# Gated delta-rule attention followed by a top-two mixture-of-experts feed-forward layer

A Trainium2 kernel in raw Bass, and a series of changes to it. Each change is traced through the code, then its result is given.

The kernel normalises each of 16 batches of 512 rows ahead of its heads and runs the 128 heads through 130 steps, in which the pool, scalar, vector and tensor engines all follow the loop nest of `supersteps`. Each `step` handles up to three heads at once: part A projects and convolves head `i`, part B builds the inverse for head `i - 1` over seven doubling levels, and part C applies the recurrent state to head `i - 2`. Matmul results live in eight PSUM banks, and the scalar and vector engines copy or combine them into SBUF buffers, many of which alternate by the parity `p`. Counting semaphores order every hand-over, with targets computed from `i`, `iB` and `iC`; `after` drops a target that is a Python integer of 0 or less. When part B of the last head is done, `lx` is reloaded with the expert weights; after the last head each batch goes through `ffn_block`, and the sync engine stores the result.

## The inputs

The reference program's inputs, by name, type and shape:

~~~text
L0_attn_x: float32 [16, 512, 256]
L0_attn_Wq: float32 [1024, 256]
L0_attn_Wk: float32 [1024, 256]
L0_attn_Wv: float32 [1024, 256]
L0_attn_wq_conv: float32 [1024, 1, 4]
L0_attn_wk_conv: float32 [1024, 1, 4]
L0_attn_wv_conv: float32 [1024, 1, 4]
L0_attn_Wfa: float32 [128, 256]
L0_attn_Wfb: float32 [1024, 128]
L0_attn_Wb: float32 [8, 256]
L0_attn_Wga: float32 [128, 256]
L0_attn_Wgb: float32 [1024, 128]
L0_attn_A_log: float32 [8]
L0_attn_dt_bias: float32 [8, 128]
L0_attn_o_norm_w: float32 [128]
L0_attn_Wo: float32 [256, 1024]
L0_ffn_gate_w: float32 [8, 256]
L0_ffn_wg: float32 [8, 128, 256]
L0_ffn_wu: float32 [8, 128, 256]
L0_ffn_wd: float32 [8, 256, 128]
L0_ffn_sg: float32 [128, 256]
L0_ffn_su: float32 [128, 256]
L0_ffn_sd: float32 [256, 128]
~~~

## The kernel

This version passes the check below. Parts that the changes do not touch are left out, as marked.

~~~python
from contextlib import ExitStack
import concourse.bass as bass
from concourse import mybir
ALU = mybir.AluOpType
ACT = mybir.ActivationFunctionType
F32 = mybir.dt.float32
U32 = mybir.dt.uint32
AX_X = mybir.AxisListType.X
P = 128
BATCH, SEQ, HID = 16, 512, 256
HEADS, TAPS = 8, 4
EXPERTS = 8
KT = HID // P
NCH = SEQ // P
HALF = P // 2
LEVELS = 7
NHEAD = BATCH * HEADS
EPS_QK, EPS_NORM, EPS_LN = 1e-6, 1e-5, 1e-5
QKV = 0
FB = QKV + KT * 3 * P
GB = FB + P
CONV = GB + P
DT = CONV + 3 * TAPS
ALOG = DT + 1
PAR = ALOG + 1
TOT_AT = [None]
# ... lines 27 to 30 left out
TOT_LEN = _at
def halves(ap, h):
    return ap.rearrange("p (m two h) -> p m two h", two=2, h=h)
def after(eng, sem, value):
    if isinstance(value, int) and value <= 0:
        return
    eng.wait_ge(sem, value)
def delta_moe(nc, x, params, wfa, wga, wb, wo, onw, gate_w, ffn_w, out):
    with ExitStack() as ctx:
        def sb(name, shape, dt=F32):
            return ctx.enter_context(nc.sbuf_tensor(name, shape, dt))
        def sem(name):
            return ctx.enter_context(nc.semaphore(name))
        bank = [ctx.enter_context(nc.psum_tensor(f"bank{n}", [P, 512], F32)) for n in range(8)]
        b_q, b_k, b_v, b_lvl, b_x, b_y, b_s, b_o = bank
        xall = sb("xall", [P, BATCH * NCH * HID])
        par = [sb(f"par{p}", [P, PAR]) for p in range(2)]
        wo_sb = sb("wo_sb", [P, HEADS * HID])
        onw_sb = sb("onw_sb", [P, 1])
        wfa_sb = sb("wfa_sb", [P, KT * P])
        wga_sb = sb("wga_sb", [P, KT * P])
        wb_sb = sb("wb_sb", [P, KT * HEADS])
        gw_sb = sb("gw_sb", [P, KT * EXPERTS])
        ident4 = sb("ident4", [P, SEQ])
# ... lines 55 to 64 left out
        gaT = sb("gaT", [P, SEQ])
        bexp = sb("bexp", [P, NCH * HEADS])
        beta = sb("beta", [P, HEADS * NCH])
        y3 = [sb(f"y{n}", [P, SEQ]) for n in "qkv"]
        q = [sb(f"q{p}", [P, SEQ]) for p in range(2)]
# ... lines 70 to 88 left out
        LT = [lx[:, l * SEQ:(l + 1) * SEQ] for l in range(LEVELS)]
        XS = [lx[:, (LEVELS + l) * SEQ:(LEVELS + l + 1) * SEQ] for l in range(LEVELS)]
        T = sb("T", [P, SEQ])
        TT = [sb(f"TT{p}", [P, SEQ]) for p in range(2)]
        AT = [sb(f"AT{p}", [P, SEQ]) for p in range(2)]
        kT = [sb(f"kT{p}", [P, 3 * P]) for p in range(2)]
        vs = [sb(f"vs{p}", [P, SEQ]) for p in range(2)]
        R = sb("R", [P, P])
        W = sb("W", [P, P])
        S = [sb(f"S{p}", [P, P]) for p in range(2)]
# ... lines 99 to 103 left out
        ogT = sb("ogT", [P, SEQ])
        names = """pool_go dve_go sp_go x_in w_in consts ident_ok zero_ok wo_ok par_in0 par_in1 amp_ok
        bn_st bn_mv bn_var bn_rs xn_ok xnT_mm xt_ev fa_mm ga_mm be_mm fa_ev ga_ev be_ev be_one beta_ok
        q_mm k_mm v_mm f_mm g_mm tap0 dtap conv_done silu_done sq_done qk_prod
        fabs e_done f_read w_done nr_done ln_done t1_done t2_done decay_done sg_done
        sums_mm tk_done raw_done rec_done sc_done lnk_done rinv_done tot_step tot_done
        kq_ready kl_ready kcopy lvl_mm lt_done qk_ev at_init t_init tt_init t_upd tt_upd
        x_mm x_ev y_mm vt_mm vt_ev kt_mm kt_ev
        ks_mm r_done z_mm w_ev su_mm s_ready o_mm osq z_done lnz_done nrm_done og_done
        ogt_mm ogt_ev out_mm x2_add
        mask_step f_w f_st f_mv f_var f_ln f_rs f_xn f_xT_mm f_xT_ev r_mm r_max r_sub r_exp r_sum r_rec r_sc
        r_gt r_eq r_eql r_any r_rank r_cw g2_mm u2_mm silu2 h2 d_mm acc stored""".split()
        s = {n: sem(n) for n in names}
        par_in = [s["par_in0"], s["par_in1"]]
        def chunk(t, n, w=P):
            return t[:, n * w:(n + 1) * w]
        def tot_view(p, level):
            return a[p][:, :] if level == 0 else tot[p][:, TOT_AT[level]:TOT_AT[level] + (SEQ >> level)]
        block = ctx.enter_context(nc.Block())
        def supersteps(eng, batch_stage, step):
            def pair(j, bt, bc, ha, hc, A=True, B=(True, True), C=(True, True)):
                for p in range(2):
                    step(2 * j + p, j, p, bt, bc, ha + p, hc + p, A, B[p], C[p])
            last = BATCH - 1
            batch_stage(0)
            pair(0, 0, 0, 0, 0, True, (False, True), (False, False))
            pair(1, 0, 0, 2, 0)
            with eng.Fori(2, HEADS // 2) as hp:
                pair(hp, 0, 0, hp * 2, hp * 2 - 2)
            with eng.Fori(1, BATCH) as b:
                batch_stage(b)
                pair(b * (HEADS // 2), b, b - 1, 0, HEADS - 2)
                with eng.Fori(1, HEADS // 2) as hp:
                    pair(b * (HEADS // 2) + hp, b, b, hp * 2, hp * 2 - 2)
            pair(NHEAD // 2, last, last, 0, HEADS - 2, False, (True, False), (True, True))
        @block.sync
        def _(sp):
            for src, dst in ((wfa, wfa_sb), (wga, wga_sb), (wb, wb_sb), (wo, wo_sb), (onw, onw_sb), (gate_w, gw_sb)):
                sp.dma_start(dst[:, :], src).then_inc(s["w_in"], 16)
            xt = x.rearrange("b (n p) d -> p (b n) d", p=P)
            for b in range(BATCH):
                sp.dma_start(xall[:, b * NCH * HID:(b + 1) * NCH * HID].rearrange("p (n d) -> p n d", d=HID),
                             xt[:, b * NCH:(b + 1) * NCH, :]).then_inc(s["x_in"], 16)
                if b == 0:
                    for p in range(2):
                        sp.dma_start(par[p][:, :], params[p]).then_inc(par_in[p], 16)
                sp.wait_ge(s["x_in"], 16 * (b + 1))
            def load(i, p, h):
                for done, value in (("g_mm", i - 1), ("conv_done", 3 * (i - 1)), ("f_read", i - 1), ("decay_done", i - 1)):
                    sp.wait_ge(s[done], value)
                    sp.sem_inc(s["sp_go"], 1)
                sp.dma_start(par[p][:, :], params[h]).then_inc(par_in[p], 16)
            with sp.Fori(1, HEADS // 2) as hp:
                for p in range(2):
                    load(2 * hp + p, p, 2 * hp + p)
            with sp.Fori(1, BATCH) as b:
                with sp.Fori(0, HEADS // 2) as hp:
                    for p in range(2):
                        load(b * HEADS + 2 * hp + p, p, 2 * hp + p)
            sp.wait_ge(s["x_mm"], LEVELS * NHEAD)
            sp.wait_ge(s["y_mm"], (LEVELS - 1) * NHEAD)
            sp.wait_ge(s["x_ev"], (LEVELS - 1) * NHEAD)
            sp.wait_ge(s["tt_upd"], LEVELS * NHEAD)
            sp.dma_start(lx[:, 0:(EXPERTS + 1) * 3 * HID], ffn_w).then_inc(s["f_w"], 16)
            ot = out.rearrange("b (n p) d -> p (b n) d", p=P)
            with sp.Fori(0, BATCH) as m:
                sp.wait_ge(s["acc"], (m + 1) * (EXPERTS + 1) * NCH)
                sp.sem_inc(s["sp_go"], 1)
                sp.dma_start(ot[:, bass.ds(m * NCH, NCH), :],
                             xall[:, bass.ds(m * (NCH * HID), NCH * HID)].rearrange("p (n d) -> p n d", d=HID)
                             ).then_inc(s["stored"], 16)
            sp.wait_ge(s["stored"], 16 * BATCH)
        @block.gpsimd
        def _(pool):
            pool.memset(ident4[:, :], 0.0).then_inc(s["mask_step"], 1)
            pool.wait_ge(s["mask_step"], 1)
            pool.affine_select(out=ident4[:, :].rearrange("p (n c) -> p n c", c=P),
                               in_=ident4[:, :].rearrange("p (n c) -> p n c", c=P), compare_op=ALU.not_equal,
                               fill=1.0, base=0, pattern=[[0, NCH], [-1, P]], channel_multiplier=1
                               ).then_inc(s["ident_ok"], 1)
            pool.memset(ones[:, :], 1.0).then_inc(s["consts"], 1)
            steps = 1
            for l in range(LEVELS):
# ... lines 187 to 196 left out
                pool.affine_select(out=mv4, in_=mv4, compare_op=ALU.is_ge, fill=0.0, base=h - 1,
                                   pattern=[[0, NCH], [2 * h, m], [0, h]], channel_multiplier=-1
                                   ).then_inc(s["consts"], 1)
            pool.memset(lower[:, :], 1.0).then_inc(s["mask_step"], 1)
            pool.wait_ge(s["mask_step"], steps + 1)
            lo = lower[:, :].rearrange("p (e f) -> p e f", f=EXPERTS)
            pool.affine_select(out=lo, in_=lo, compare_op=ALU.is_gt, fill=0.0, base=0,
                               pattern=[[1, EXPERTS], [-1, EXPERTS]], channel_multiplier=0).then_inc(s["consts"], 1)
            def step(i, j, p, bt, bc, ha, hc, A, B, C):
                iB, iC, pB = i - 1, i - 2, 1 - p
                def kl_update(l):
                    h = 1 << l
                    pool.wait_ge(s["lvl_mm"], LEVELS * iB + l + 1)
                    if l == 0:
                        after(pool, s["kt_mm"], iB)
                        src = halves(k[pB][:, :], h)[:, :, 0, :]
                        pool.wait_ge(s["silu_done"], 3 * iB + 2)
                    else:
                        pool.wait_ge(s["kl_ready"], LEVELS * iB + l)
                        if l == 1:
                            pool.wait_ge(s["kcopy"], iB + 1)
                        src = halves(kl[:, :], h)[:, :, 0, :]
                    totr = tot_view(pB, l).rearrange("p (m two) -> p m two", two=2)[:, :, 1:2]
                    pool.tensor_tensor(halves(kl[:, :], h)[:, :, 0, :], src,
                                       totr.broadcast_to([P, SEQ // (2 * h), h]), ALU.mult
                                       ).then_inc(s["kl_ready"], 1)
                if B:
                    after(pool, s["x_mm"], LEVELS * iB)
                    after(pool, s["t_upd"], (LEVELS - 1) * iB)
                    pool.sem_inc(s["pool_go"], 1)
                    pool.tensor_copy(T[:, :], ident4[:, :]).then_inc(s["t_init"], 1)
                    after(pool, s["z_mm"], NCH * (iB - 1))
                    pool.sem_inc(s["pool_go"], 1)
                    pool.tensor_copy(TT[pB][:, :], ident4[:, :]).then_inc(s["tt_init"], 1)
                    pool.wait_ge(s["tot_done"], iB + 1)
                    for l in range(4):
                        kl_update(l)
                if A:
                    pool.wait_ge(s["ln_done"], i + 1)
                    pool.tensor_tensor(e_sb[:, :], e_sb[:, :], w_sb[:, :], ALU.subtract).then_inc(s["t1_done"], 1)
                    pool.wait_ge(s["t1_done"], i + 1)
                    pool.wait_ge(s["f_read"], i + 1)
                    pool.tensor_tensor(e_sb[:, :], e_sb[:, :], m_sb[:, :], ALU.subtract).then_inc(s["t2_done"], 1)
                if B:
                    kl_update(4)
                    kl_update(5)
                if A:
                    pool.wait_ge(s["decay_done"], i + 1)
                    after(pool, s["s_ready"], 3 * (i - 1))
                    for l in range(1, LEVELS + 1):
                        if l > 1:
                            pool.wait_ge(s["tot_step"], (LEVELS - 1) * i + l - 1)
                        two = tot_view(p, l - 1).rearrange("p (m two) -> p m two", two=2)
                        pool.tensor_tensor(tot_view(p, l).unsqueeze(2), two[:, :, 0:1], two[:, :, 1:2], ALU.mult
                                           ).then_inc(s["tot_step" if l < LEVELS else "tot_done"], 1)
                    pool.wait_ge(s["silu_done"], 3 * i + 3)
                    pool.tensor_tensor(y3[2][:, :], q[p][:, :], k[p][:, :], ALU.mult).then_inc(s["qk_prod"], 1)
                if B:
                    kl_update(6)
            supersteps(pool, lambda bn: None, step)
        @block.scalar
        def _(act):
            def batch_stage(bn):
                act.wait_ge(s["bn_var"], bn + 1)
                act.activation(rstd[:, :], rstd[:, :], ACT.Ln).then_inc(s["bn_rs"], 1)
                act.wait_ge(s["bn_rs"], 2 * bn + 1)
                act.activation(rstd[:, :], rstd[:, :], ACT.Exp, scale=-0.5).then_inc(s["bn_rs"], 1)
                for t in range(KT):
                    act.wait_ge(s["xnT_mm"], KT * bn + t + 1)
                    act.activation(chunk(xT, t, SEQ), bank[t][:, :], ACT.Copy).then_inc(s["xt_ev"], 1)
                act.wait_ge(s["fa_mm"], bn + 1)
                act.activation(faT[:, :], b_v[:, :], ACT.Copy).then_inc(s["fa_ev"], 1)
                act.wait_ge(s["ga_mm"], bn + 1)
                act.activation(gaT[:, :], b_q[:, :], ACT.Copy).then_inc(s["ga_ev"], 1)
                act.wait_ge(s["be_mm"], bn + 1)
                after(act, s["beta_ok"], bn)
                act.activation(bexp[:, :], b_k[:, 0:NCH * HEADS], ACT.Exp, scale=-1.0).then_inc(s["be_ev"], 1)
            def step(i, j, p, bt, bc, ha, hc, A, B, C):
                iB, iC, pB = i - 1, i - 2, 1 - p
                def tap0(t, mm):
                    act.wait_ge(s[mm], i + 1)
                    if t == 0:
                        act.wait_ge(par_in[p], 16 * (j + 1))
                        after(act, s["sums_mm"], i)
                    at = CONV + t * TAPS + TAPS - 1
                    act.activation(y3[t][:, :], bank[t][:, :], ACT.Copy, scale=par[p][:, at:at + 1]
                                   ).then_inc(s["tap0"], 1)
                def x_evict(l):
                    h = 1 << l
                    act.wait_ge(s["x_mm"], LEVELS * iB + l + 1)
                    after(act, s["y_mm"], (LEVELS - 1) * iB - (LEVELS - 1) + l)
                    if l == 1:
                        act.wait_ge(s["zero_ok"], 1)
                    act.activation(halves(XS[l], h)[:, :, 0, :],
                                   b_x[:, 0:NCH * HALF].rearrange("p (m h) -> p m h", h=h), ACT.Copy
                                   ).then_inc(s["x_ev"], 1)
                def w_evict(n):
                    act.wait_ge(s["z_mm"], NCH * iC + n + 1)
                    act.wait_ge(s["sc_done"], iC + 1)
                    act.activation(W[:, :], b_s[:, P:2 * P], ACT.Copy, scale=sc[p][:, n:n + 1]).then_inc(s["w_ev"], 1)
# ... lines 297 to 310 left out
                if B:
                    x_evict(1)
                if C:
                    w_evict(2)
# ... lines 315 to 321 left out
                if B:
                    x_evict(2)
                if C:
                    w_evict(3)
# ... lines 326 to 328 left out
                if B:
                    x_evict(3)
                if C:
                    act.wait_ge(s["o_mm"], NCH * (iC + 1))
                    after(act, s["z_done"], iC)
                    for n in range(NCH):
                        if n:
                            act.wait_ge(s["osq"], NCH * iC + n)
                        act.activation(junk[:, :], chunk(b_o, n), ACT.Square, accum_out=ss[:, n:n + 1]
                                       ).then_inc(s["osq"], 1)
                if B:
                    act.wait_ge(s["vt_mm"], iB + 1)
                    act.wait_ge(s["rinv_done"], iB + 1)
                    after(act, s["o_mm"], NCH * (iB - 1))
                    for n in range(NCH):
                        ins = act.activation(chunk(vs[pB], n), chunk(b_v, n), ACT.Copy, scale=rinv[pB][:, n:n + 1])
                    ins.then_inc(s["vt_ev"], 1)
                if B:
                    x_evict(4)
                if C:
                    act.wait_ge(s["z_done"], iC + 1)
                    act.activation(nrm[:, :], zz[:, :], ACT.Ln).then_inc(s["lnz_done"], 1)
                    act.wait_ge(s["lnz_done"], iC + 1)
                    act.activation(nrm[:, :], nrm[:, :], ACT.Exp, scale=-0.5).then_inc(s["nrm_done"], 1)
                if A:
                    act.wait_ge(s["t2_done"], i + 1)
                    act.wait_ge(s["amp_ok"], i + 1)
                    after(act, s["lvl_mm"], LEVELS * (i - 1))
                    after(act, s["tot_done"], i - 1)
                    act.activation(a[p][:, :], e_sb[:, :], ACT.Exp, scale=amp[p][:, 0:1]).then_inc(s["decay_done"], 1)
                if A:
                    after(act, s["vt_mm"], i - 1)
                    for t, dst in enumerate((q, k, v)):
                        act.wait_ge(s["conv_done"], 3 * i + t + 1)
                        act.activation(dst[p][:, :], y3[t][:, :], ACT.Silu).then_inc(s["silu_done"], 1)
                    for t, src in enumerate((q, k)):
                        act.wait_ge(s["silu_done"], 3 * i + t + 1)
                        act.activation(y3[t][:, :], src[p][:, :], ACT.Square).then_inc(s["sq_done"], 1)
                    act.wait_ge(s["g_mm"], i + 1)
                    after(act, s["og_done"], i - 1)
                    act.activation(sg[p][:, :], b_k[:, :], ACT.Sigmoid).then_inc(s["sg_done"], 1)
                if B:
                    x_evict(5)
                if C:
                    act.wait_ge(s["ogt_mm"], iC + 1)
                    after(act, s["out_mm"], 2 * iC)
                    act.activation(ogT[:, :], b_k[:, :], ACT.Copy).then_inc(s["ogt_ev"], 1)
                if B:
                    x_evict(6)
                    act.wait_ge(s["kt_mm"], iB + 1)
                    act.activation(kT[pB][:, :], b_x[:, 0:3 * P], ACT.Copy).then_inc(s["kt_ev"], 1)
                if A:
                    act.wait_ge(s["tk_done"], i + 1)
                    after(act, s["vt_ev"], i - 1)
                    act.activation(lnk[:, :], tk[p][:, 4:8], ACT.Ln).then_inc(s["lnk_done"], 1)
                    act.wait_ge(s["lnk_done"], i + 1)
                    act.activation(rinv[p][:, :], lnk[:, :], ACT.Exp, scale=0.5).then_inc(s["rinv_done"], 1)
            supersteps(act, batch_stage, step)
            def ffn_block(m):
                act.wait_ge(s["f_var"], m + 1)
                act.activation(rstd[:, :], rstd[:, :], ACT.Ln).then_inc(s["f_ln"], 1)
                act.wait_ge(s["f_ln"], m + 1)
                act.activation(rstd[:, :], rstd[:, :], ACT.Exp, scale=-0.5).then_inc(s["f_rs"], 1)
                for t in range(KT):
                    act.wait_ge(s["f_xT_mm"], KT * m + t + 1)
                    act.activation(chunk(xT, t, SEQ), bank[t][:, :], ACT.Copy).then_inc(s["f_xT_ev"], 1)
                act.wait_ge(s["r_sub"], m + 1)
                act.activation(bexp[:, :], bexp[:, :], ACT.Exp).then_inc(s["r_exp"], 1)
                for e in range(EXPERTS + 1):
                    n = m * (EXPERTS + 1) + e
                    act.wait_ge(s["g2_mm"], n + 1)
                    after(act, s["h2"], n - 1 if (e > 1 or isinstance(m, int)) else n - 1)
                    act.activation(q[e % 2][:, :], bank[3 + 2 * (e % 2)][:, :], ACT.Silu).then_inc(s["silu2"], 1)
            ffn_block(0)
            with act.Fori(1, BATCH) as m:
                ffn_block(m)
        @block.vector
        def _(dve):
            dve.memset(lx[:, :], 0.0).then_inc(s["zero_ok"], 1)
            dve.wait_ge(s["w_in"], 16 * 6)
            dve.tensor_scalar(wo_sb[:, :], wo_sb[:, :], onw_sb[:, 0:1], None, ALU.mult).then_inc(s["wo_ok"], 1)
            dve.wait_ge(s["consts"], 2 + LEVELS)
            dve.wait_ge(s["ident_ok"], 1)
            dve.wait_ge(s["zero_ok"], 1)
            def layernorm(m, st, mvs, var, rs, done, waits, sems):
                for n in range(NCH):
                    ins = dve.bn_stats(chunk(stats, n, 6), xall[:, bass.ds(m * (NCH * HID) + n * HID, HID)])
                ins.then_inc(s[st], 1)
                dve.wait_ge(s[st], m + 1)
                dve.sem_inc(s["dve_go"], 1)
                for n in range(NCH):
                    ins = dve.bn_aggr(chunk(mv, n, 2), chunk(stats, n, 6))
                ins.then_inc(s[mvs], 1)
                dve.wait_ge(s[mvs], m + 1)
                dve.tensor_scalar(rstd[:, :].unsqueeze(2),
                                  mv[:, :].rearrange("p (n two) -> p n two", two=2)[:, :, 1:2],
                                  EPS_LN, None, ALU.add).then_inc(s[var], 1)
                dve.wait_ge(s[rs], sems * (m + 1))
                for sem_, value in waits:
                    after(dve, s[sem_], value)
                for n in range(NCH):
                    ins = dve.tensor_scalar(chunk(xn, n, HID), xall[:, bass.ds(m * (NCH * HID) + n * HID, HID)],
                                            mv[:, 2 * n:2 * n + 1], rstd[:, n:n + 1], ALU.subtract, ALU.mult)
                ins.then_inc(s[done], 1)
            def batch_stage(bn):
                dve.wait_ge(s["x_in"], bn * 16 + 16)
                layernorm(bn, "bn_st", "bn_mv", "bn_var", "bn_rs", "xn_ok", [("xnT_mm", KT * bn)], 2)
                dve.wait_ge(s["be_ev"], bn + 1)
                dve.tensor_scalar(bexp[:, :], bexp[:, :], 1.0, None, ALU.add).then_inc(s["be_one"], 1)
                dve.wait_ge(s["be_one"], bn + 1)
                dve.reciprocal(beta[:, :].rearrange("p (h n) -> p n h", n=NCH),
                               bexp[:, :].rearrange("p (n h) -> p n h", h=HEADS)).then_inc(s["beta_ok"], 1)
            def step(i, j, p, bt, bc, ha, hc, A, B, C):
                iB, iC, pB = i - 1, i - 2, 1 - p
# ... lines 443 to 455 left out
                def kq_update(l):
                    h = 1 << l
                    m = SEQ // (2 * h)
                    dve.wait_ge(s["kq_ready"], (LEVELS + 1) * iB + l + 1)
                    if l == 0:
                        dve.wait_ge(s["tot_done"], iB + 1)
                    totl = tot_view(pB, l).rearrange("p (m two) -> p m two", two=2)[:, :, 0:1]
                    for part in range(2):
                        view = halves(chunk(kq[pB], part, SEQ), h)[:, :, 1, :]
                        ins = dve.tensor_tensor(view, view, totl.broadcast_to([P, m, h]), ALU.mult)
                    ins.then_inc(s["kq_ready"], 1)
                def qk_evict(l):
                    h = 1 << l
                    if l == 0:
                        dve.wait_ge(s["at_init"], iB + 1)
                    else:
                        dve.wait_ge(s["qk_ev"], LEVELS * iB + l)
                    dve.sem_inc(s["dve_go"], 1)
                    dve.copy_predicated(halves(AT[pB][:, :], h)[:, :, 1, :],
                                        mask[l][:, :].bitcast(U32).rearrange("p (m h) -> p m h", h=h),
                                        b_lvl[:, 256:512].rearrange("p (m h) -> p m h", h=h)).then_inc(s["qk_ev"], 1)
                def t_update(l):
                    h = 1 << l
                    tl = halves(T[:, :], h)[:, :, 0, :]
                    tr = halves(TT[pB][:, :], h)[:, :, 1, :]
                    if l == 0:
                        dve.wait_ge(s["t_init"], iB + 1)
                        dve.wait_ge(s["tt_init"], iB + 1)
                        dve.wait_ge(s["x_mm"], LEVELS * iB + 1)
                        dve.wait_ge(s["lt_done"], LEVELS * iB + 1)
# ... lines 486 to 497 left out
                def conv(t):
                    dve.wait_ge(s["tap0"], 3 * i + t + 1)
                    for d in range(1, TAPS):
                        at = CONV + t * TAPS + TAPS - 1 - d
                        if d > 1:
                            dve.wait_ge(s["dtap"], 2 * (3 * i + t) + d - 1)
                        ins = dve.scalar_tensor_tensor(out=y3[t][:, d:SEQ], in0=bank[t][:, 0:SEQ - d],
                                                       scalar=par[p][:, at:at + 1], in1=y3[t][:, d:SEQ],
                                                       op0=ALU.mult, op1=ALU.add)
                        ins.then_inc(s["dtap" if d < TAPS - 1 else "conv_done"], 1)
                def s_update(n):
                    dve.wait_ge(s["su_mm"], 3 * iC + n + 1)
# ... lines 510 to 519 left out
                def residual(n):
                    dve.wait_ge(s["ks_mm"], 3 * iC + n)
                    dve.wait_ge(s["vt_ev"], iC + 1)
                    dve.tensor_tensor(R[:, :], chunk(vs[p], n), b_s[:, 0:P], ALU.subtract).then_inc(s["r_done"], 1)
                for slot in range(8):
# ... lines 525 to 537 left out
                    if A and slot == 3:
                        dve.wait_ge(s["fabs"], i + 1)
                        after(dve, s["t2_done"], i)
                        dve.tensor_scalar(m_sb[:, :], b_q[:, :], par[p][:, DT:DT + 1], 0.0, ALU.add, ALU.max
                                          ).then_inc(s["f_read"], 1)
                        dve.wait_ge(s["e_done"], i + 1)
                        dve.tensor_scalar(w_sb[:, :], e_sb[:, :], 1.0, None, ALU.add).then_inc(s["w_done"], 1)
# ... lines 545 to 560 left out
                    if A and slot == 6:
                        dve.wait_ge(s["decay_done"], i + 1)
                        after(dve, s["o_mm"], NCH * (i - 1))
                        dve.wait_ge(s["silu_done"], 3 * i + 2)
# ... lines 565 to 587 left out
                    if A and slot == 7:
# ... lines 589 to 591 left out
                        ins.then_inc(s["at_init"], 1)
            supersteps(dve, batch_stage, step)
            def ffn_block(m):
                layernorm(m, "f_st", "f_mv", "f_var", "f_rs", "f_xn", [("f_xT_mm", KT * m)], 1)
                E8 = [P, NCH, EXPERTS]
                lg = b_v[:, 0:NCH * EXPERTS].rearrange("p (n e) -> p n e", e=EXPERTS)
                ex = bexp[:, :].rearrange("p (n e) -> p n e", e=EXPERTS)
                score = beta[:, :].rearrange("p (n e) -> p n e", e=EXPERTS)
                gt = e_sb[:, 0:256].rearrange("p (n e f) -> p n e f", n=NCH, e=EXPERTS)
                eq = w_sb[:, 0:256].rearrange("p (n e f) -> p n e f", n=NCH, e=EXPERTS)
                e84 = [P, NCH, EXPERTS, EXPERTS]
                dve.wait_ge(s["r_mm"], m + 1)
                dve.tensor_reduce(rec[:, :], lg, AX_X, ALU.max).then_inc(s["r_max"], 1)
                dve.wait_ge(s["r_max"], m + 1)
                dve.tensor_tensor(ex, lg, rec[:, :].unsqueeze(2).broadcast_to(E8), ALU.subtract).then_inc(s["r_sub"], 1)
                dve.wait_ge(s["r_exp"], m + 1)
                dve.tensor_reduce(zz[:, :], ex, AX_X, ALU.add).then_inc(s["r_sum"], 1)
                dve.wait_ge(s["r_sum"], m + 1)
                dve.reciprocal(ss[:, :], zz[:, :]).then_inc(s["r_rec"], 1)
                dve.wait_ge(s["r_rec"], m + 1)
                dve.tensor_tensor(score, ex, ss[:, :].unsqueeze(2).broadcast_to(E8), ALU.mult).then_inc(s["r_sc"], 1)
                dve.wait_ge(s["r_sc"], m + 1)
                other = score.unsqueeze(2).broadcast_to(e84)
                own = score.unsqueeze(3).broadcast_to(e84)
                dve.tensor_tensor(gt, other, own, ALU.is_gt).then_inc(s["r_gt"], 1)
                dve.tensor_tensor(eq, other, own, ALU.is_equal).then_inc(s["r_eq"], 1)
                dve.wait_ge(s["r_eq"], m + 1)
                lows = lower[:, :].rearrange("p (e f) -> p e f", f=EXPERTS).unsqueeze(1).broadcast_to(e84)
                dve.tensor_tensor(eq, eq, lows, ALU.mult).then_inc(s["r_eql"], 1)
                dve.wait_ge(s["r_eql"], m + 1)
                dve.wait_ge(s["r_gt"], m + 1)
                dve.tensor_tensor(gt, gt, eq, ALU.add).then_inc(s["r_any"], 1)
                dve.wait_ge(s["r_any"], m + 1)
                dve.tensor_reduce(ex, gt, AX_X, ALU.add).then_inc(s["r_rank"], 1)
                dve.wait_ge(s["r_rank"], m + 1)
                dve.scalar_tensor_tensor(out=ex, in0=ex, scalar=1.5, in1=score, op0=ALU.is_lt, op1=ALU.mult
                                         ).then_inc(s["r_cw"], 1)
                dve.wait_ge(s["r_cw"], m + 1)
                def hidden(e):
                    n = m * (EXPERTS + 1) + e
                    dve.wait_ge(s["silu2"], n + 1)
                    dve.wait_ge(s["u2_mm"], n + 1)
                    after(dve, s["d_mm"], 2 * (n - 1))
                    dve.tensor_tensor(k[e % 2][:, :], q[e % 2][:, :], bank[4 + 2 * (e % 2)][:, :], ALU.mult
                                      ).then_inc(s["h2"], 1)
                def add(e):
                    n = m * (EXPERTS + 1) + e
                    for t in range(NCH):
                        if t % 2 == 0:
                            dve.wait_ge(s["d_mm"], 2 * n + t // 2 + 1)
                        after(dve, s["acc"], NCH * n + t - NCH + 1)
                        at = bass.ds(m * (NCH * HID) + t * HID, HID)
                        dve.scalar_tensor_tensor(
                            out=xall[:, at], in0=bank[7 if t < 2 else 2][:, (t % 2) * HID:(t % 2 + 1) * HID],
                            scalar=1.0 if e == EXPERTS else bexp[:, t * EXPERTS + e:t * EXPERTS + e + 1],
                            in1=xall[:, at], op0=ALU.mult, op1=ALU.add).then_inc(s["acc"], 1)
                hidden(0)
                for e in range(EXPERTS + 1):
                    if e < EXPERTS:
                        hidden(e + 1)
                    add(e)
            dve.wait_ge(s["x2_add"], 2 * NHEAD)
            ffn_block(0)
            with dve.Fori(1, BATCH) as m:
                ffn_block(m)
        @block.tensor
        def _(pe):
            pe.wait_ge(s["ident_ok"], 1)
            pe.wait_ge(s["consts"], 1)
            pe.wait_ge(s["w_in"], 16 * 6)
            pe.wait_ge(s["zero_ok"], 1)
            pe.wait_ge(s["wo_ok"], 1)
            def turn_x(dst_sem):
                for t in range(KT):
                    for n in range(NCH):
                        ins = pe.transpose(chunk(bank[t], n), xn[:, n * HID + t * P:n * HID + (t + 1) * P], ident)
                    ins.then_inc(s[dst_sem], 1)
            def batch_stage(bn):
                pe.wait_ge(s["xn_ok"], bn + 1)
                after(pe, s["x2_add"], 2 * (HEADS * bn - 2))
                turn_x("xnT_mm")
                pe.wait_ge(s["xt_ev"], KT * (bn + 1))
                after(pe, s["raw_done"], HEADS * bn)
                for w, dst, done in ((wfa_sb, b_v, "fa_mm"), (wga_sb, b_q, "ga_mm")):
                    for t in range(KT):
                        ins = pe.matmul(dst[:, :], chunk(w, t), chunk(xT, t, SEQ), start=t == 0, stop=t == KT - 1)
                    ins.then_inc(s[done], 1)
                for n in range(NCH):
                    for t in range(KT):
                        ins = pe.matmul(b_k[:, n * HEADS:(n + 1) * HEADS], xT[:, t * SEQ + n * P:t * SEQ + (n + 1) * P],
                                        chunk(wb_sb, t, HEADS), start=t == 0, stop=t == KT - 1)
                ins.then_inc(s["be_mm"], 1)
            def step(i, j, p, bt, bc, ha, hc, A, B, C):
                iB, iC, pB = i - 1, i - 2, 1 - p
                def project(t, done):
                    for kt in range(KT):
                        at = QKV + (kt * 3 + t) * P
                        ins = pe.matmul(bank[t][:, :], par[p][:, at:at + P], chunk(xT, kt, SEQ),
                                        start=kt == 0, stop=kt == KT - 1)
                    ins.then_inc(s[done], 1)
                def level(l):
                    h = 1 << l
# ... lines 694 to 745 left out
                def k_times_s(n):
                    pe.wait_ge(s["s_ready"], 3 * iC + n)
                    pe.matmul(b_s[:, 0:P], chunk(kq[p], n), S[(n - 1) % 2][:, :], start=True, stop=True
                              ).then_inc(s["ks_mm"], 1)
                def solve(n):
                    if n == 0:
                        pe.wait_ge(s["tt_upd"], LEVELS * (iC + 1))
                        pe.wait_ge(s["kq_ready"], (LEVELS + 1) * (iC + 1))
                        pe.wait_ge(s["vt_ev"], iC + 1)
                        after(pe, s["w_ev"], NCH * iC)
                    else:
                        pe.wait_ge(s["r_done"], 3 * iC + n)
                    pe.matmul(b_s[:, P:2 * P], chunk(TT[p], n), R[:, :] if n else chunk(vs[p], 0),
                              start=True, stop=True).then_inc(s["z_mm"], 1)
                for slot in range(8):
# ... lines 761 to 777 left out
                    if slot == 3 and A:
                        pe.wait_ge(s["conv_done"], 3 * i + 1)
                        pe.matmul(b_q[:, :], par[p][:, FB:FB + P], faT[:, :], start=True, stop=True
                                  ).then_inc(s["f_mm"], 1)
                    if slot == 4 and B:
                        if A:
                            pe.wait_ge(s["conv_done"], 3 * i + 3)
                        else:
                            pe.wait_ge(s["raw_done"], i)
# ... lines 787 to 790 left out
                    if slot == 5 and A:
                        pe.wait_ge(s["conv_done"], 3 * i + 2)
                        for n in range(NCH):
                            ins = pe.matmul(chunk(b_k, n), chunk(gaT, n), par[p][:, GB:GB + P], start=True, stop=True)
                        ins.then_inc(s["g_mm"], 1)
                    if slot == 6 and C:
                        if A:
# ... lines 798 to 810 left out
                    if slot == 7 and C:
                        if A:
                            pe.wait_ge(s["f_read"], i + 1)
                        pe.wait_ge(s["ogt_ev"], iC + 1)
                        for half in range(2):
# ... lines 816 to 819 left out
                    if slot == 7 and A:
                        if B:
                            pe.wait_ge(s["vt_ev"], iB + 1)
                        pe.wait_ge(s["conv_done"], 3 * i + 3)
                        pe.wait_ge(s["sq_done"], 2 * i + 2)
                        pe.wait_ge(s["qk_prod"], i + 1)
# ... lines 826 to 830 left out
                    if slot == 7 and B:
# ... lines 832 to 835 left out
                        ins.then_inc(s["kt_mm"], 1)
            supersteps(pe, batch_stage, step)
            def ffn_block(m):
                pe.wait_ge(s["f_xn"], m + 1)
                turn_x("f_xT_mm")
                pe.wait_ge(s["f_xT_ev"], KT * (m + 1))
                after(pe, s["acc"], m * (EXPERTS + 1) * NCH)
                for n in range(NCH):
                    for t in range(KT):
                        ins = pe.matmul(b_v[:, n * EXPERTS:(n + 1) * EXPERTS],
                                        xT[:, t * SEQ + n * P:t * SEQ + (n + 1) * P], chunk(gw_sb, t, EXPERTS),
                                        start=t == 0, stop=t == KT - 1)
                ins.then_inc(s["r_mm"], 1)
                def up(e):
                    n = m * (EXPERTS + 1) + e
                    for part, done, free in ((0, "g2_mm", "silu2"), (1, "u2_mm", "h2")):
                        after(pe, s[free], n - 1)
                        for t in range(KT):
                            at = e * 3 * HID + part * HID + t * P
                            ins = pe.matmul(bank[3 + part + 2 * (e % 2)][:, :], lx[:, at:at + P], chunk(xT, t, SEQ),
                                            start=t == 0, stop=t == KT - 1)
                        ins.then_inc(s[done], 1)
                def down(e):
                    n = m * (EXPERTS + 1) + e
                    pe.wait_ge(s["h2"], n + 1)
                    if e == 0:
                        pe.wait_ge(s["r_sub"], m + 1)
                    for t in range(NCH):
                        if t % 2 == 0:
                            after(pe, s["acc"], NCH * n + t - 2)
                        ins = pe.matmul(bank[7 if t < 2 else 2][:, (t % 2) * HID:(t % 2 + 1) * HID],
                                        chunk(k[e % 2], t), lx[:, (3 * e + 2) * HID:(3 * e + 3) * HID],
                                        start=True, stop=True)
                        if t % 2:
                            ins.then_inc(s["d_mm"], 1)
                up(0)
                for e in range(EXPERTS + 1):
                    if e < EXPERTS:
                        up(e + 1)
                    down(e)
            pe.wait_ge(s["f_w"], 16)
            pe.wait_ge(s["x2_add"], 2 * NHEAD)
            pe.wait_ge(s["og_done"], NHEAD)
            ffn_block(0)
            with pe.Fori(1, BATCH) as m:
                ffn_block(m)
def kernel(**inputs):
    import numpy as np
    import concourse.bacc as bacc
    from concourse.bass_utils import run_bass_kernel_spmd
    A = {n.split("_", 2)[2]: np.asarray(v) for n, v in inputs.items()}
    def down_first(w):
        return w.reshape(w.shape[0], -1, P).transpose(2, 1, 0)
    qkv = np.stack([down_first(A[n]).reshape(P, KT, HEADS, P) for n in ("Wq", "Wk", "Wv")], 2)
    par = np.concatenate([
        qkv.transpose(3, 0, 1, 2, 4).reshape(HEADS, P, KT * 3 * P),
        A["Wfb"].reshape(HEADS, P, P).transpose(0, 2, 1),
        A["Wgb"].reshape(HEADS, P, P).transpose(0, 2, 1),
        *(A[n].reshape(HEADS, P, TAPS) for n in ("wq_conv", "wk_conv", "wv_conv")),
        A["dt_bias"].reshape(HEADS, P, 1),
        np.broadcast_to(A["A_log"].reshape(HEADS, 1, 1), (HEADS, P, 1))], 2)
    gates = np.concatenate([A["wg"], A["sg"][None]], 0)
    ups = np.concatenate([A["wu"], A["su"][None]], 0)
# ... lines 899 to 916 left out
    args = [nc.dram_tensor(n, v.shape, mybir.dt.from_np(v.dtype), kind="ExternalInput").ap()
            for n, v in arrays.items()]
    out = nc.dram_tensor("out_dram", (BATCH, SEQ, HID), F32, kind="ExternalOutput").ap()
# ... lines 920 to 923 left out
~~~

## The check

Each version is built for the chip and then run in the instruction-level simulator with its race detector on. The run must end, and the outputs must be finite and agree with the reference within bounds. A version can fail by a data race (a PSUM bank conflict among them), a semaphore race, a deadlock, NaN or inf, wrong values, a read of memory that it has not written, or a refusal by the build. The simulator fills memory that was never written with NaN and refuses most reads of bytes that still belong to an earlier tile.

## Change 1, to the kernel above

This one passes the check and is taken as given; a later change starts from it.

~~~diff
--- before.py
+++ after.py
@@ -149,9 +149,11 @@
                         sp.dma_start(par[p][:, :], params[p]).then_inc(par_in[p], 16)
                 sp.wait_ge(s["x_in"], 16 * (b + 1))
             def load(i, p, h):
-                for done, value in (("g_mm", i - 1), ("conv_done", 3 * (i - 1)), ("f_read", i - 1), ("decay_done", i - 1)):
-                    sp.wait_ge(s[done], value)
-                    sp.sem_inc(s["sp_go"], 1)
+                sp.wait_ge(s["g_mm"], i - 1)
+                sp.wait_ge(s["conv_done"], 3 * (i - 1))
+                sp.wait_ge(s["f_read"], i - 1)
+                sp.wait_ge(s["decay_done"], i - 1)
+                sp.sem_inc(s["sp_go"], 1)
                 sp.dma_start(par[p][:, :], params[h]).then_inc(par_in[p], 16)
             with sp.Fori(1, HEADS // 2) as hp:
                 for p in range(2):
~~~

## Change 2, to the kernel above

~~~diff
--- before.py
+++ after.py
@@ -5,6 +5,7 @@
 ACT = mybir.ActivationFunctionType
 F32 = mybir.dt.float32
 U32 = mybir.dt.uint32
+LN_EXP = "natural_log_exp_and_others"
 AX_X = mybir.AxisListType.X
 P = 128
 BATCH, SEQ, HID = 16, 512, 256
@@ -256,6 +257,7 @@
             supersteps(pool, lambda bn: None, step)
         @block.scalar
         def _(act):
+            act.preload_act_table_set(LN_EXP)
             def batch_stage(bn):
                 act.wait_ge(s["bn_var"], bn + 1)
                 act.activation(rstd[:, :], rstd[:, :], ACT.Ln).then_inc(s["bn_rs"], 1)
@@ -367,6 +369,7 @@
                     act.wait_ge(s["g_mm"], i + 1)
                     after(act, s["og_done"], i - 1)
                     act.activation(sg[p][:, :], b_k[:, :], ACT.Sigmoid).then_inc(s["sg_done"], 1)
+                    act.preload_act_table_set(LN_EXP)
                 if B:
                     x_evict(5)
                 if C:
@@ -385,6 +388,7 @@
                     act.activation(rinv[p][:, :], lnk[:, :], ACT.Exp, scale=0.5).then_inc(s["rinv_done"], 1)
             supersteps(act, batch_stage, step)
             def ffn_block(m):
+                act.preload_act_table_set(LN_EXP)
                 act.wait_ge(s["f_var"], m + 1)
                 act.activation(rstd[:, :], rstd[:, :], ACT.Ln).then_inc(s["f_ln"], 1)
                 act.wait_ge(s["f_ln"], m + 1)
~~~

The change adds calls of `preload_act_table_set(LN_EXP)` at the start of the scalar block, after the `Sigmoid` activation and at the start of `ffn_block`. Two things are to be checked: whether every activation, across loop back edges too, runs with a table set that holds its function, and whether the set named by `LN_EXP` serves the `Ln`, `Exp` and other activations that follow each preload.

The printed lines of the scalar block use `Ln`, `Exp`, `Copy`, `Square`, `Silu` and `Sigmoid`. Each preload, by its name, adds a table selection to the scalar queue: the call names no buffer, and no `then_inc` or wait is attached. Semaphore counts and the order of the activations stay as they were. The Trainium skill, "ScalarE: Activation LUTs", states that a back-end pass puts a load before every activation that needs one. The `Silu` and `Sigmoid` activations that follow a preload of another set therefore get their own load. That covers the back edges too, where a body can start with the set left by the previous trip.

`LN_EXP` is `"natural_log_exp_and_others"`, a set that the same page lists as holding both exp and ln, with copy in every set. After the first preload comes `batch_stage(0)` with `Ln`, `Exp` and `Copy`. After `Sigmoid` come `Copy` in `x_evict(5)`, `ogT`, `x_evict(6)` and `kT`, then `Ln` into `lnk` and `Exp` into `rinv`. In `ffn_block`, `Ln`, `Exp`, `Copy` and the `Exp` on `bexp` precede `Silu`. Each of these runs is served by the named set.

Verdict: it passes the check.

Result: the version passed the check.

## Change 3, on top of change 1

~~~diff
--- before.py
+++ after.py
@@ -124,17 +124,16 @@
             def pair(j, bt, bc, ha, hc, A=True, B=(True, True), C=(True, True)):
                 for p in range(2):
                     step(2 * j + p, j, p, bt, bc, ha + p, hc + p, A, B[p], C[p])
-            last = BATCH - 1
             batch_stage(0)
             pair(0, 0, 0, 0, 0, True, (False, True), (False, False))
-            pair(1, 0, 0, 2, 0)
-            with eng.Fori(2, HEADS // 2) as hp:
-                pair(hp, 0, 0, hp * 2, hp * 2 - 2)
-            with eng.Fori(1, BATCH) as b:
-                batch_stage(b)
-                pair(b * (HEADS // 2), b, b - 1, 0, HEADS - 2)
+            with eng.Fori(0, BATCH - 1) as b:
                 with eng.Fori(1, HEADS // 2) as hp:
                     pair(b * (HEADS // 2) + hp, b, b, hp * 2, hp * 2 - 2)
+                batch_stage(b + 1)
+                pair(b * (HEADS // 2) + HEADS // 2, b + 1, b, 0, HEADS - 2)
+            last = BATCH - 1
+            with eng.Fori(1, HEADS // 2) as hp:
+                pair(hp + last * (HEADS // 2), last, last, hp * 2, hp * 2 - 2)
             pair(NHEAD // 2, last, last, 0, HEADS - 2, False, (True, False), (True, True))
         @block.sync
         def _(sp):
~~~

The change regroups the loops of `supersteps`, moving the former peeled `pair(1, ...)` into a nested loop and running `batch_stage(b + 1)` before the last pair of each outer iteration. Two things are to be checked: whether the `after` targets at steps 2 and 3 remain valid as runtime waits, and whether every engine still meets each `pair` and `batch_stage` in the same order with the same arguments.

At step 2, `i`, `iB` and `iC` are 2, 1 and 0; at step 3 they are 3, 2 and 1. In the printed code, `z_mm` on Pool gets `NCH * (iB - 1)` = 0 and 4, `o_mm` on the scalar engine the same, `z_done` gets `iC` = 0 and 1, `out_mm` gets `2 * iC` = 0 and 2, and `w_ev` gets `NCH * iC` = 0 and 4. The other printed targets are positive, such as `lvl_mm` with 7 and 14. A runtime value no longer takes the early return of `after`, but a wait for 0 holds at once, and the positive targets were waits already. No printed target is negative.

`batch_stage(0)` and pair 0 stay in front. Outer trip `b`, 0 to 14, runs pairs `4b + 1` to `4b + 3`, then `batch_stage(b + 1)`, then pair `4b + 4` with `b + 1, b, 0, 6`. For `b` = 0, `hp` = 1 the arguments are 1, 0, 0, 2, 0, those of the peeled call. The tail runs pairs 61 to 63 for batch 15, and pair 64 closes. Pool, scalar, vector and tensor engines all call this one function, so all meet that sequence.

Verdict: it passes the check.

Result: the version passed the check.

## Change 4, on top of change 2

~~~diff
--- before.py
+++ after.py
@@ -257,7 +257,6 @@
             supersteps(pool, lambda bn: None, step)
         @block.scalar
         def _(act):
-            act.preload_act_table_set(LN_EXP)
             def batch_stage(bn):
                 act.wait_ge(s["bn_var"], bn + 1)
                 act.activation(rstd[:, :], rstd[:, :], ACT.Ln).then_inc(s["bn_rs"], 1)
@@ -369,7 +368,6 @@
                     act.wait_ge(s["g_mm"], i + 1)
                     after(act, s["og_done"], i - 1)
                     act.activation(sg[p][:, :], b_k[:, :], ACT.Sigmoid).then_inc(s["sg_done"], 1)
-                    act.preload_act_table_set(LN_EXP)
                 if B:
                     x_evict(5)
                 if C:
~~~

The change removes the `preload_act_table_set(LN_EXP)` calls at the start of the scalar block and after the `Sigmoid` activation, leaving the one in `ffn_block`. Two things are to be checked: whether the `Ln` and `Exp` activations of `batch_stage` and `step` run with a table set that holds them, and whether the preload left in `ffn_block` is valid on entry and after the `Silu` activations.

`batch_stage` runs `Ln` and `Exp` on `rstd` and `Exp` into `bexp`; the printed lines of `step` run `Ln` into `nrm` and `lnk`, `Exp` into `nrm`, `a[p]` and `rinv[p]`, and between them `Silu`, `Square` and `Sigmoid`. The removed calls carried no buffer and no semaphore, so no wait or count changes. The Trainium skill, "ScalarE: Activation LUTs", says that a pass of the compiler back end puts a load before every activation that needs one. The first `Ln` of the block and the first `Ln` or `Exp` after a `Sigmoid` therefore get their load without the explicit calls.

`LN_EXP` is still defined at the top of the file, and its remaining user is `ffn_block`. There the preload is the first instruction both of `ffn_block(0)`, entered after `supersteps`, and of every trip of `act.Fori(1, BATCH)`, whose previous body ends in nine `Silu` activations. Each entry thus selects the set with exp and ln afresh. `Ln`, `Exp`, the `Copy` evictions and the `Exp` on `bexp` follow it before any `Silu`, and `Silu` gets its load from the same pass.

Verdict: it passes the check.

Result: the version passed the check.
